# Leaf attention: weight loads and segment clears split into small transfers and moved to the GpSimd queue, and the next-batch transposes and value splits rescheduled through shared helpers

A Trainium2 kernel in raw Bass, reviewed for correctness before it was run.

## The reference

~~~python
import numpy as np
import jax
import jax.numpy as jnp
def _softmax(x, axis=-1):
    return jax.nn.softmax(x, axis=axis)
def _gelu(x):
    return jax.nn.gelu(x, approximate=True)
def _silu(x):
    return jax.nn.silu(x)
def _sigmoid(x):
    return jax.nn.sigmoid(x)
def _layernorm(x, axis=-1, eps=1e-05):
    m = jnp.mean(x, axis=axis, keepdims=True)
    v = jnp.var(x, axis=axis, keepdims=True)
    return (x - m) / jnp.sqrt(v + eps)
def _scatter_add(tgt, idx, src, axis=0):
    return tgt.at[idx].add(src)
def _segment_sum(src, seg, n):
    return jax.ops.segment_sum(src, seg, n)
kernel_name = 'mk_seq_postln_d1_jaxref_r4_fe2dde'
def setup_inputs(seed: int=0):
    np.random.seed(seed)
    _w = jnp.asarray
    def _L0_attn_setup():
        import jax, jax.numpy as jnp
        import numpy as np
        import math
        NUM_HEADS = 16
        ATTN_WIDTH = 64
        key = jax.random.key(seed)
        ks = jax.random.split(key, 5)
        B, S, C, H = (2, 512, 256, 256)
        scale = 0.02
        return {'x': jax.random.normal(ks[0], (B, S, C), dtype=jnp.float32), 'Wq': jax.random.normal(ks[1], (C, H), dtype=jnp.float32) * scale, 'Wk': jax.random.normal(ks[2], (C, H), dtype=jnp.float32) * scale, 'Wv': jax.random.normal(ks[3], (C, H), dtype=jnp.float32) * scale, 'Wo': jax.random.normal(ks[4], (H, C), dtype=jnp.float32) * scale}
    _L0_attn_in = _L0_attn_setup()
    def _L0_ffn_setup():
        import jax, jax.numpy as jnp
        import numpy as np
        LATENT = 256
        LEAF_W = 64
        DEPTH = 4
        N_LEAVES = 2 ** DEPTH
        N_NODES = 2 ** DEPTH - 1
        B, S = (4, 512)
        def _fff_params(key, prefix):
            ks = jax.random.split(key, 4)
            d, h, l, n = (LATENT, LEAF_W, N_LEAVES, N_NODES)
            s_in = 1.0 / np.sqrt(d).astype(np.float32)
            s_h = 1.0 / np.sqrt(h).astype(np.float32)
            return {f'{prefix}_node_w': jax.random.normal(ks[0], (n, d), jnp.float32) * s_in, f'{prefix}_node_b': jax.random.normal(ks[1], (n,), jnp.float32) * s_in, f'{prefix}_w1': jax.random.normal(ks[2], (l, d, h), jnp.float32) * s_in, f'{prefix}_b1': jnp.zeros((l, h), jnp.float32), f'{prefix}_w2': jax.random.normal(ks[3], (l, h, d), jnp.float32) * s_h, f'{prefix}_b2': jnp.zeros((l, d), jnp.float32)}
        def _fff(x, node_w, node_b, w1, b1, w2, b2):
            Bx, Sx, D = x.shape
            xf = x.reshape(-1, D)
            N = xf.shape[0]
            cur = jnp.zeros((N,), jnp.int32)
            for _ in range(DEPTH):
                pw = node_w[cur]
                score = jnp.einsum('nd,nd->n', xf, pw) + node_b[cur]
                cur = 2 * cur + 1 + (score >= 0).astype(jnp.int32)
            leaf = cur - N_NODES
            sel = jax.nn.one_hot(leaf, N_LEAVES, dtype=xf.dtype)
            hidden_all = jax.nn.relu(jnp.einsum('nd,ldh->lnh', xf, w1) + b1[:, None, :])
            hidden = hidden_all * sel.T[:, :, None]
            out = jnp.einsum('lnh,lho->no', hidden, w2) + sel @ b2
            return out.reshape(Bx, Sx, D)
        key = jax.random.key(seed)
        kx, kq, kk, kv = jax.random.split(key, 4)
        inp = {'x': jax.random.normal(kx, (B, S, LATENT), jnp.float32)}
        inp.update(_fff_params(kq, 'q'))
        inp.update(_fff_params(kk, 'k'))
        inp.update(_fff_params(kv, 'v'))
        return inp
    _L0_ffn_in = _L0_ffn_setup()
    _d = {'L0_attn_x': _L0_attn_in['x'], 'L0_attn_Wq': _L0_attn_in['Wq'], 'L0_attn_Wk': _L0_attn_in['Wk'], 'L0_attn_Wv': _L0_attn_in['Wv'], 'L0_attn_Wo': _L0_attn_in['Wo'], 'L0_ffn_q_node_w': _L0_ffn_in['q_node_w'], 'L0_ffn_q_node_b': _L0_ffn_in['q_node_b'], 'L0_ffn_q_w1': _L0_ffn_in['q_w1'], 'L0_ffn_q_b1': _L0_ffn_in['q_b1'], 'L0_ffn_q_w2': _L0_ffn_in['q_w2'], 'L0_ffn_q_b2': _L0_ffn_in['q_b2'], 'L0_ffn_k_node_w': _L0_ffn_in['k_node_w'], 'L0_ffn_k_node_b': _L0_ffn_in['k_node_b'], 'L0_ffn_k_w1': _L0_ffn_in['k_w1'], 'L0_ffn_k_b1': _L0_ffn_in['k_b1'], 'L0_ffn_k_w2': _L0_ffn_in['k_w2'], 'L0_ffn_k_b2': _L0_ffn_in['k_b2'], 'L0_ffn_v_node_w': _L0_ffn_in['v_node_w'], 'L0_ffn_v_node_b': _L0_ffn_in['v_node_b'], 'L0_ffn_v_w1': _L0_ffn_in['v_w1'], 'L0_ffn_v_b1': _L0_ffn_in['v_b1'], 'L0_ffn_v_w2': _L0_ffn_in['v_w2'], 'L0_ffn_v_b2': _L0_ffn_in['v_b2']}
    _x0 = _d['L0_attn_x']
    _d['L0_attn_x'] = jax.random.normal(jax.random.fold_in(jax.random.key(seed), 1), (8, 1024, 256), dtype=_x0.dtype)
    del _x0
    return _d
def reference(L0_attn_x, L0_attn_Wq, L0_attn_Wk, L0_attn_Wv, L0_attn_Wo, L0_ffn_q_node_w, L0_ffn_q_node_b, L0_ffn_q_w1, L0_ffn_q_b1, L0_ffn_q_w2, L0_ffn_q_b2, L0_ffn_k_node_w, L0_ffn_k_node_b, L0_ffn_k_w1, L0_ffn_k_b1, L0_ffn_k_w2, L0_ffn_k_b2, L0_ffn_v_node_w, L0_ffn_v_node_b, L0_ffn_v_w1, L0_ffn_v_b1, L0_ffn_v_w2, L0_ffn_v_b2):
    def _L0_attn_ref(x, Wq, Wk, Wv, Wo):
        import jax, jax.numpy as jnp
        import numpy as np
        import math
        NUM_HEADS = 16
        ATTN_WIDTH = 64
        B, S, C = x.shape
        H = NUM_HEADS
        dh = Wq.shape[1] // H
        def split_heads(t):
            return t.reshape(B, S, H, dh).transpose(0, 2, 1, 3)
        q = split_heads(x @ Wq)
        k = split_heads(x @ Wk)
        v = split_heads(x @ Wv)
        scores = jnp.einsum('bhqd,bhkd->bhqk', q, k) / math.sqrt(dh)
        scores = jnp.exp(scores - jnp.max(scores, axis=-1, keepdims=True))
        i = jnp.arange(S)[:, None]
        j = jnp.arange(S)[None, :]
        d = j - i
        half = ATTN_WIDTH // 2
        mask = (d <= half - 1) & (d >= -half)
        scores = jnp.where(mask, scores, 0.0)
        weights = jax.nn.softmax(scores, axis=-1)
        out = jnp.einsum('bhqk,bhkd->bhqd', weights, v)
        out = out.transpose(0, 2, 1, 3).reshape(B, S, H * dh)
        return out @ Wo
    def _L0_ffn_ref(x, q_node_w, q_node_b, q_w1, q_b1, q_w2, q_b2, k_node_w, k_node_b, k_w1, k_b1, k_w2, k_b2, v_node_w, v_node_b, v_w1, v_b1, v_w2, v_b2):
        import jax, jax.numpy as jnp
        import numpy as np
        LATENT = 256
        LEAF_W = 64
        DEPTH = 4
        N_LEAVES = 2 ** DEPTH
        N_NODES = 2 ** DEPTH - 1
        B, S = (4, 512)
        def _fff_params(key, prefix):
            ks = jax.random.split(key, 4)
            d, h, l, n = (LATENT, LEAF_W, N_LEAVES, N_NODES)
            s_in = 1.0 / np.sqrt(d).astype(np.float32)
            s_h = 1.0 / np.sqrt(h).astype(np.float32)
            return {f'{prefix}_node_w': jax.random.normal(ks[0], (n, d), jnp.float32) * s_in, f'{prefix}_node_b': jax.random.normal(ks[1], (n,), jnp.float32) * s_in, f'{prefix}_w1': jax.random.normal(ks[2], (l, d, h), jnp.float32) * s_in, f'{prefix}_b1': jnp.zeros((l, h), jnp.float32), f'{prefix}_w2': jax.random.normal(ks[3], (l, h, d), jnp.float32) * s_h, f'{prefix}_b2': jnp.zeros((l, d), jnp.float32)}
        def _fff(x, node_w, node_b, w1, b1, w2, b2):
            Bx, Sx, D = x.shape
            xf = x.reshape(-1, D)
            N = xf.shape[0]
            cur = jnp.zeros((N,), jnp.int32)
            for _ in range(DEPTH):
                pw = node_w[cur]
                score = jnp.einsum('nd,nd->n', xf, pw) + node_b[cur]
                cur = 2 * cur + 1 + (score >= 0).astype(jnp.int32)
            leaf = cur - N_NODES
            sel = jax.nn.one_hot(leaf, N_LEAVES, dtype=xf.dtype)
            hidden_all = jax.nn.relu(jnp.einsum('nd,ldh->lnh', xf, w1) + b1[:, None, :])
            hidden = hidden_all * sel.T[:, :, None]
            out = jnp.einsum('lnh,lho->no', hidden, w2) + sel @ b2
            return out.reshape(Bx, Sx, D)
        q = _fff(x, q_node_w, q_node_b, q_w1, q_b1, q_w2, q_b2)
        k = _fff(x, k_node_w, k_node_b, k_w1, k_b1, k_w2, k_b2)
        v = _fff(x, v_node_w, v_node_b, v_w1, v_b1, v_w2, v_b2)
        scale = 1.0 / np.sqrt(LATENT).astype(np.float32)
        attn = jax.nn.softmax(jnp.einsum('bqd,bkd->bqk', q, k) * scale, axis=-1)
        return jnp.einsum('bqk,bkd->bqd', attn, v)
    x = L0_attn_x
    x = _layernorm(x + _L0_attn_ref(x, L0_attn_Wq, L0_attn_Wk, L0_attn_Wv, L0_attn_Wo), axis=-1)
    x = _layernorm(x + _L0_ffn_ref(x, L0_ffn_q_node_w, L0_ffn_q_node_b, L0_ffn_q_w1, L0_ffn_q_b1, L0_ffn_q_w2, L0_ffn_q_b2, L0_ffn_k_node_w, L0_ffn_k_node_b, L0_ffn_k_w1, L0_ffn_k_b1, L0_ffn_k_w2, L0_ffn_k_b2, L0_ffn_v_node_w, L0_ffn_v_node_b, L0_ffn_v_w1, L0_ffn_v_b1, L0_ffn_v_w2, L0_ffn_v_b2), axis=-1)
    return x
_drawn_inputs = setup_inputs
def setup_inputs(seed=0):
    import zlib
    import numpy as np
    out = dict(_drawn_inputs(seed))
    spreads = {'L0_ffn_q_b1': (0.0, 0.8),
     'L0_ffn_q_b2': (0.0, 0.8),
     'L0_ffn_k_b1': (0.0, 0.8),
     'L0_ffn_k_b2': (0.0, 0.8),
     'L0_ffn_v_b1': (0.0, 0.628),
     'L0_ffn_v_b2': (0.0, 0.324)}
    factors = {'L0_attn_Wq': 8.0,
     'L0_attn_Wk': 8.0,
     'L0_attn_Wv': 8.0,
     'L0_attn_Wo': 8.0,
     'L0_ffn_q_node_w': 4.778,
     'L0_ffn_q_node_b': 8.0,
     'L0_ffn_q_w1': 5.577,
     'L0_ffn_q_w2': 4.635,
     'L0_ffn_k_node_w': 4.694,
     'L0_ffn_k_node_b': 8.0,
     'L0_ffn_k_w1': 5.46,
     'L0_ffn_k_w2': 4.635,
     'L0_ffn_v_node_b': 4.153}
    for name, (base, spread) in spreads.items():
        noise = np.random.default_rng([zlib.crc32(name.encode()), seed]).standard_normal(out[name].shape)
        drawn = base * np.exp(spread * noise) if base else spread * noise
        out[name] = jnp.asarray(drawn.astype(out[name].dtype))
    for name, factor in factors.items():
        out[name] = (out[name] * factor).astype(out[name].dtype)
    return out
~~~

## The kernel before

This version passed the check below.

Parts that the change does not touch are left out, as marked.

~~~python
from contextlib import ExitStack
import concourse.bass as bass
from concourse import mybir
from concourse.alu_op_type import AluOpType as ALU
ACT = mybir.ActivationFunctionType
F32 = mybir.dt.float32
F32R = mybir.dt.float32r
BF16 = mybir.dt.bfloat16
P = 128
LN_EPS = 1e-5
B, S, C = 8, 1024, 256
HEADS, DH = 16, 16
WIN = 64
HALO = WIN // 2
QT = S // P
NBLK = S // WIN
GH = 8
DV = DH + 1
XPAD = HALO + S + (P - HALO)
VT = XPAD // P
KPAD = HALO + S + HALO
STEPS = GH * QT
SPLIT_ROWS = 6 * DH
ROWS = SPLIT_ROWS + 3
NETS = 3
LEAVES, LEAF_W = 16, 64
NODES = LEAVES - 1
NODE_PAD = 16
NCOL = NETS * LEAVES
TILE = 256
N_TILES = (B * S + LEAVES * (TILE - 1)) // TILE
TAB = 48
STRIDE = B * S + TILE
SPARE = LEAVES * STRIDE
IN_ROWS = SPARE + TILE
OUT_ROWS = N_TILES * TILE
THRESHOLDS = B * S // TILE
TREE = 8
PICK = 3
SETUP = 4
PIECES = 6
JOBS = {
# ... lines 43 to 45 left out
START = {
# ... lines 47 to 49 left out
MAX_AT = (18, 34, 50, 66)
PROJ = "qkd"
WIN_LAGS = (29, 31)
EXP_LAGS, EXP2_LAG = (30, 32), 33
BASE_LAG = 34
PV_LAGS = (34, 35, 36, 37)
TOTAL_LAG, PAIR_LAG = 38, 39
VALUES_AT = (24, 45)
SUM_COPY_AT = 61
OUTSIDE = -30000.0
STATS_LAGS = 3, 4, 5
SPREAD_AT, NORM_FIRST = 18, 20
NODES_AT = (42, 58, 74, 90)
TREE_AT, SCATTER_AT, SCATTER_EVERY = 27, 60, 4
STACK_INC = 16 * 6
CONSTANTS = 19
# ... lines 66 to 86 left out
ALL_JOBS = "TqkXVSORK"
SPLIT_JOBS = "TqkXR"
def wait(eng, sem, value):
    if isinstance(value, int) and value <= 0:
        return
    eng.wait_ge(sem, value)
def alone(eng):
    eng.nop(nofuse=True)
def reuse(s, banks):
    return banks if s >= banks else next(n for n in range(1, STEPS + 1) if (s - n) % STEPS % banks == s % banks)
def wait_alone(eng, sem, value):
    if not isinstance(value, int) or value > 0:
        eng.wait_ge(sem, value)
        alone(eng)
class Shared:
    def __init__(self, nc, ctx):
        def sb(name, shape, dt=F32):
            return ctx.enter_context(nc.sbuf_tensor(name, shape, dt))
        self.xs = [nc.dram_tensor(f"sorted_x{n}", (IN_ROWS, C), F32).ap() for n in range(NETS)]
# ... lines 106 to 116 left out
    def scatter(self, pool, b, n, t, done):
        where = self.slot[:, b, NETS * t + n:NETS * t + n + 1]
        pool.indirect_dma_start(self.xs[n][:, :], bass.IndirectOffsetOnAxis(ap=where, axis=0),
                                self.y[:, b % 2, t, :], None, bounds_check=IN_ROWS - 1).then_inc(done, 16)
def window_attention(nc, x, w_q, w_k, w_v, w_o, nets, x1, keep):
    with ExitStack() as ctx:
        def sb(name, shape, dt=F32):
            return ctx.enter_context(nc.sbuf_tensor(name, shape, dt))
        def psum(name, shape):
            return ctx.enter_context(nc.psum_tensor(name, shape, F32))
        def sem(name):
            return ctx.enter_context(nc.semaphore(name))
# ... lines 129 to 291 left out
        def _(sp):
# ... lines 293 to 318 left out
            def load_nodes():
                wait_alone(sp, s_nz, 5)
                for n, (node_w, nb, _, _, _, _) in enumerate(nets):
                    sp.dma_start(node_raw[NODE_PAD * n:NODE_PAD * n + NODES, :], node_w).then_inc(s_small, 16)
                    sp.dma_start(node_b[:, n, 0:NODES], nb.partition_broadcast(P)).then_inc(s_small, 16)
            def load_stack(b, g, h):
                u = 2 * b + g
# ... lines 326 to 332 left out
                for parts, stack, cols in ((q_parts, q_stack, slice(0, S)),
# ... lines 334 to 339 left out
                    for i, src in enumerate(sources):
                        sp.dma_start(stack[half * i:half * i + half, h, cols], src).then_inc(s_stack[h], 16)
            def store(b):
                wait_alone(sp, s_norm, QT * (b + 1))
# ... lines 344 to 347 left out
        def _(pool):
# ... lines 349 to 394 left out
            def table(i):
                if i < LEAVES:
                    nc.gpsimd.memset(start_row[:, :, i:i + 1], float(STRIDE * i)).then_inc(s_tables, 1)
                elif i < LEAVES + THRESHOLDS:
                    k = i - LEAVES
                    nc.gpsimd.memset(threshold[:, k:k + 1], float(TILE * k)).then_inc(s_tables, 1)
                elif i < LEAVES + THRESHOLDS + TAB:
                    k = i - LEAVES - THRESHOLDS
                    nc.gpsimd.memset(tile_no[:, k:k + 1], float(k)).then_inc(s_tables, 1)
            def unit(b, g):
                u = 2 * b + g
                for s in range(STEPS):
# ... lines 407 to 439 left out
                    if s == SUM_COPY_AT and g == 0 and 0 <= b < B:
                        pool.wait_ge(s_jdone, before(ALL_JOBS, b, 0, JOBS[0].index("S0")) + 1)
                        wait(pool, s_tot, 2 * GH * b)
                        alone(pool)
# ... lines 444 to 459 left out
            def values(b, g):
                pool.wait_ge(s_jdone, before(ALL_JOBS, b, 0, JOBS[0].index("V4")) + 1)
                wait(pool, s_pv, GH * (2 * b + g - 1))
                alone(pool)
# ... lines 464 to 467 left out
            def pair(b, g, w, p):
                k = 4 * w + p
                pool.wait_ge(s_inv, k + 1)
                if p == 0:
                    wait(pool, s_jdone, before(ALL_JOBS, w // 2, w % 2, JOBS[w % 2].index("T1") + 1))
                t = total[:, p % 2].rearrange("p (a q) d -> p a q d", a=2)
                r = inv[:, p % 2].rearrange("p (a q) -> p a q", a=2).unsqueeze(3).to_broadcast([P, 2, QT, DH])
# ... lines 475 to 478 left out
            def spread(b):
                pool.wait_ge(s_mv, QT * (b + 1))
                alone(pool)
                nc.gpsimd.tensor_scalar(var_eps[:], mean_var[:, :, 1], LN_EPS, None, ALU.add).then_inc(s_veps, 1)
                pool.wait_ge(s_veps, b + 1)
                nc.gpsimd.tensor_tensor(rstd[:], var_eps[:], neg_half[:], ALU.pow).then_inc(s_rstd, 1)
# ... lines 485 to 488 left out
        def _(pe):
            pe.wait_ge(s_const, 3)
            def three(out, l_hi, l_lo, r_hi, r_lo, first, last):
                for n, (l, r) in enumerate(((l_hi, r_hi), (l_lo, r_hi), (l_hi, r_lo))):
                    ins = nc.tensor.matmul(out, l, r, start=first and n == 0, stop=last and n == 2)
# ... lines 494 to 670 left out
        def _(act):
# ... lines 672 to 674 left out
            def job(b, g, j, kind, i):
# ... lines 676 to 687 left out
                if kind == "X":
                    at = HALO + 512 * (i % 2)
                    nc.scalar.activation(xt_hi[:, i // 2, at:at + 512], p_job[:], ACT.Copy).then_inc(s_jact, 1)
                if kind in PROJ:
                    if kind == "q" and i == 0:
# ... lines 693 to 732 left out
            def first_exponential(k, h, half):
                act.wait_ge(s_win if half else s_win0, k + 1)
                if half == 0:
                    wait(act, s_pv, k - 1)
# ... lines 737 to 743 left out
        def _(dve):
# ... lines 745 to 754 left out
            def job(b, g, j, kind, i):
# ... lines 756 to 771 left out
                if kind == "K":
                    r = b - 2
                    known = next_row[(r - 1) % 2][:] if r else start_row[:].rearrange("p n l -> p (n l)")
                    dve.wait_ge(s_tables, LEAVES)
                    wait(dve, s_parts, before(PROJ, b, g, j))
                    nc.vector.tensor_tensor(row.rearrange("p (t n) l -> p t (n l)", n=NETS),
                                            p_job[:, 0:QT * NCOL].rearrange("p (t k) -> p t k", t=QT),
                                            known.unsqueeze(1).to_broadcast([P, QT, NCOL]), ALU.add).then_inc(s_pick, 1)
                    nc.vector.tensor_tensor(next_row[r % 2][:], known, p_job[:, QT * NCOL:(QT + 1) * NCOL],
                                            ALU.add).then_inc(s_jdone, 1)
# ... lines 782 to 820 left out
            def tree(r, k):
# ... lines 822 to 828 left out
                parent, nodes_of, child = ((level1[:], slice(1, 3), level2[:]), (level2[:], slice(3, 7), level3[:]),
                                           (level3[:], slice(7, 15), sel[:, r, 0:QT * NETS, :]))[(k - 1) // 2]
                dve.wait_ge(s_tree, first + 1 + k)
                if k % 2:
                    nc.vector.tensor_tensor(child[:, :, 1::2], parent, go[:, :, nodes_of], ALU.mult).then_inc(s_tree, 1)
# ... lines 834 to 836 left out
            def slots(r, lag):
# ... lines 838 to 840 left out
                if lag == 4:
                    nc.vector.tensor_reduce(slot_f[:, r], row, mybir.AxisListType.X, ALU.add).then_inc(s_pick, 1)
                if lag == 5:
                    nc.vector.tensor_copy(slot[:, r, :], slot_f[:, r]).then_inc(s_slot, 1)
# ... lines 845 to 907 left out
            def totals(b, w, o, h):
# ... lines 909 to 912 left out
                if h == 0 and o == 0:
                    dve.wait_ge(s_jdone, before(ALL_JOBS, w // 2, 0, JOBS[0].index("S0")) + 1)
                if h == 0 and o == 1:
                    dve.wait_ge(s_vsum1, w // 2 + 1)
                bank = p_pv[:, 0:2 * QT * DV].rearrange("p (q n d) -> p q n d", n=2, d=DV)
                for n in (0, 1):
                    rows = slice(64 * n, 64 * n + 64)
                    ins = nc.vector.tensor_tensor(total[rows, h // 2 % 2, QT * (h % 2):QT * (h % 2) + QT, :],
                                                  bank[rows, :, n, :],
                                                  v_sum[o][rows, h, :].unsqueeze(1).to_broadcast([64, QT, DV]),
                                                  ALU.add)
                ins.then_inc(s_tot, 1)
            batches(unit)
ITEMS = [(n, i) for n in range(NETS) for i in range(N_TILES)]
LAST = len(ITEMS)
STEPS2 = B * QT
QK_JOBS = 8
QK_FIRST = 2 * N_TILES + 12
QK_EVERY = 4
X_TILES = 6
Y_TILES = 3
LEAD = 4
GROUP = 16
def leaf_attention(nc, x1, nets, out, keep):
    with ExitStack() as ctx:
        def sb(name, shape, dt=F32):
            return ctx.enter_context(nc.sbuf_tensor(name, shape, dt))
        def psum(name, shape):
            return ctx.enter_context(nc.psum_tensor(name, shape, F32))
        def sem(name):
            return ctx.enter_context(nc.semaphore(name))
        xs = keep.xs
        ys = [nc.dram_tensor(f"sorted_y{n}", (OUT_ROWS, C), F32).ap() for n in range(NETS)]
        SLOT = 69632
        batch_arena = keep.y_at
        assert nc.sbuf_base == batch_arena + 16384
        sb("batch_rest", [P, 16384 // 4])
        arena = (nc.sbuf_base + 31) // 32 * 32
        sb("weights_arena", [P, 2 * SLOT // 4])
        def at(name, offset, shape, dt=F32):
            return nc.alloc_sbuf_tensor_at(name, shape, dt, offset=offset)
        w1 = [at(f"w1_{i}", arena + SLOT * i, [P, LEAVES, 5, LEAF_W], F32R) for i in (0, 1)]
        w2 = [at(f"w2_{i}", arena + SLOT * i + 20480, [P, 2, LEAVES, C], F32R) for i in (0, 1)]
        b2 = [at(f"b2_{i}", arena + SLOT * i + 53248, [P, LEAVES * C]) for i in (0, 1)]
        raw = [at(f"raw{i}", arena + SLOT * (1 - i), [P, NETS, QT, C]) for i in (0, 1)]
        qk_hi = [at(f"qk_hi{i}", arena + SLOT * (1 - i) + 24576, [P, 2, 2, S], F32R) for i in (0, 1)]
        qk_lo = [at(f"qk_lo{i}", arena + SLOT * (1 - i) + 40960, [P, 2, 2, S], F32R) for i in (0, 1)]
        pt_hi = at("pt_hi", arena + 57344, [P, 2, QT, P], F32R)
        pt_lo = at("pt_lo", arena + SLOT + 57344, [P, 2, QT, P], F32R)
# ... lines 962 to 1059 left out
        TAB_ZERO = 2
        TAB_NET = [TAB_ZERO + 10 + 8 * (n + 1) for n in range(NETS)]
        def batch_rows(t, b):
            return t[b].rearrange("(t p) c -> p t c", p=P)
        def tile_rows(t, g):
            return t[g // QT, P * (g % QT):P * (g % QT) + P, :]
        def loaded(eng, table, first, count, top_value):
            _, values = nc.values_load_multi_w_load_instructions(
                table[0:1, first:first + count], [eng], min_val=0, max_val=top_value,
                skip_runtime_bounds_check_because="the tables are clamped to these bounds where they are made")
            return values
        def leaf_of(eng, values, n, i):
            if i % GROUP == 0:
                values[n] = loaded(eng, tile_leaf[:, n], i, GROUP, LEAVES - 1)
            return values[n][i % GROUP]
        def weight_piece(n, k):
            s = n % 2
            if k < 2:
                return w1[s][:, :, k, :], w1[s][:, :, 2 + k, :]
            ls = slice(4 * (k - 2), 4 * (k - 2) + 4)
            return w2[s][:, 0, ls, :], w2[s][:, 1, ls, :]
        def late_piece(j):
            n, k = (1, j - 16) if j < N_TILES else (2, j - N_TILES - 16)
            return (n, k // 4) if k >= 0 and k % 4 == 0 and k // 4 < PIECES else None
        def early_job(j):
            k = j - QK_FIRST
            return k // QK_EVERY if k >= 0 and k % QK_EVERY == 0 and k // QK_EVERY < QK_JOBS else None
        def all_stored(eng, n):
            for i in range(3):
                eng.wait_ge(s_ys[i], 16 * len([j for j in range(N_TILES * (n + 1)) if j % 3 == i]))
        def job_part(b, r):
            net, i = r // 4, r % 4
            return net, 2 * i, slice(TILE * i, TILE * i + TILE)
        @block.sync
        def _(sp):
            sp.wait_ge(s_set, SETUP)
            def weights(n):
                _, _, a1, c1, a2, c2 = nets[n]
                s = n % 2
                for c in (0, 1):
                    sp.dma_start(w1[s][:, :, 2 + c, :].bitcast(F32),
                                 a1[:, P * c:P * c + P, :].rearrange("l p h -> p l h")).then_inc(s_wl[n], 16)
                for half in (0, 1):
                    sp.dma_start(w2[s][64 * half:64 * half + 64, 1].bitcast(F32),
                                 a2.rearrange("l h c -> h l c")).then_inc(s_wl[n], 16)
                for r in (0, 32):
                    sp.dma_start(w1[s][r:r + 1, :, 4, :].bitcast(F32), c1.unsqueeze(0)).then_inc(s_wl[n], 16)
                sp.dma_start(b2[s][:], c2.rearrange("l c -> (l c)").partition_broadcast(P)).then_inc(s_wl[n], 16)
            weights(0)
            for n in range(NETS):
                sp.dma_start(xs[n][SPARE:SPARE + TILE, :].rearrange("(p j) c -> p j c", p=P),
                             zeros[:]).then_inc(s_spare, 16)
            def clear_ends(n, first, count):
                for at_row in loaded(mybir.EngineType.SP, zero_at, LEAVES * n + first, count, SPARE - TILE):
                    sp.dma_start(xs[n][bass.ds(at_row, TILE), :].rearrange("(p j) c -> p j c", p=P),
                                 zeros[:]).then_inc(s_zero[n], 16)
            sp.wait_ge(s_tab, TAB_ZERO)
            for q in range(4):
                clear_ends(0, 4 * q, 4)
            in_rows = {}
            for j in range(LAST + LEAD):
                if j < LAST:
                    n, i = ITEMS[j]
                    if i == 0:
                        sp.wait_ge(s_tab, TAB_NET[n])
                        sp.wait_ge(s_scat[n], 16 * QT)
                        sp.wait_ge(s_zero[n], 16 * LEAVES)
                        sp.wait_ge(s_spare, 16 * NETS)
                    if i % GROUP == 0:
                        in_rows[n] = loaded(mybir.EngineType.SP, tile_in[:, n], i, GROUP, SPARE)
                    wait(sp, s_ft, j - X_TILES + 1)
                    sp.dma_start(xr[:, j % X_TILES], xs[n][bass.ds(in_rows[n][i % GROUP], TILE), :]
                                 .rearrange("(p j) c -> p j c", p=P)).then_inc(s_xl[j % X_TILES], 16)
                    if j == X_TILES - 1:
                        weights(1)
                    if n == 0 and i % 4 == 2 and X_TILES <= i < 34 + X_TILES - 2:
                        q = (i - X_TILES) // 4
                        clear_ends(1 + q // 4, 4 * (q % 4), 4)
                if j >= LEAD:
                    n, i = ITEMS[j - LEAD]
                    if n == 0 and i == N_TILES - 1:
                        sp.wait_ge(s_ev, N_TILES)
                        weights(2)
            all_stored(sp, 2)
            for g in range(STEPS2 + 2):
                if g < STEPS2:
                    wait(sp, s_store[g % 4], 16 * (g // 4))
                    sp.dma_start(y[:, g % 4], tile_rows(x1, g)).then_inc(s_res[g % 4], 16)
                if g >= 2:
                    sp.wait_ge(s_norm, g - 1)
                    sp.dma_start(tile_rows(out, g - 2), y[:, (g - 2) % 4]).then_inc(s_store[(g - 2) % 4], 16)
            for i in range(4):
                sp.wait_ge(s_store[i], 16 * STEPS2 // 4)
        @block.gpsimd
        def _(pool):
            for i in (0, 1):
                nc.gpsimd.memset(w1[i][:, :, 4, :].bitcast(F32), 0.0).then_inc(s_set, 1)
            nc.gpsimd.memset(zeros[:], 0.0).then_inc(s_set, 1)
            nc.gpsimd.memset(neg_half[:], -0.5).then_inc(s_set, 1)
            for n in range(NETS):
                for t in range(QT):
                    keep.scatter(pool, B - 1, n, t, s_scat[n])
            def gather(b, n, t):
                where = place[:, b, NETS * t + n:NETS * t + n + 1]
                done = s_gq[b % 2] if n < 2 else s_gv[b % 2]
                pool.indirect_dma_start(raw[b % 2][:, n, t, :], None, ys[n][:, :],
                                        bass.IndirectOffsetOnAxis(ap=where, axis=0),
                                        bounds_check=OUT_ROWS - 1).then_inc(done, 16)
            pool.wait_ge(s_place, B)
            all_stored(pool, 1)
            for n in (0, 1):
                for t in range(QT):
                    gather(0, n, t)
            all_stored(pool, 2)
            for t in range(QT):
                gather(0, 2, t)
            for n in range(NETS):
                for t in range(QT):
# ... lines 1178 to 1194 left out
        def _(pe):
            def three(out_, l_hi, l_lo, r_hi, r_lo, first, last):
                for n, (l, r) in enumerate(((l_hi, r_hi), (l_lo, r_hi), (l_hi, r_lo))):
                    ins = nc.tensor.matmul(out_, l, r, start=first and n == 0, stop=last and n == 2)
                return ins
            leaves = {}
            def tile_transposes(j):
                pe.wait_ge(s_xl[j % X_TILES], 16 * (j // X_TILES + 1))
                wait(pe, s_flo, j - 1)
                for c in (0, 1):
# ... lines 1205 to 1220 left out
            def second_layer(j):
                n, i = ITEMS[j]
                leaf = leaf_of(mybir.EngineType.PE, leaves, n, i)
                if i == 0:
                    pe.wait_ge(s_wlo[n], PIECES)
                pe.wait_ge(s_hlo, j + 1)
                wait(pe, s_ev, j - 1)
                w = [w2[n % 2][:, k].rearrange("p l c -> p (l c)")[:, bass.ds(leaf * C, C)] for k in (0, 1)]
                for t in (0, 1):
# ... lines 1230 to 1233 left out
                ins.then_inc(s_l2, 1)
            def qk_transposes(b, r):
                net, t0, _ = job_part(b, r)
                k = QK_JOBS * b + r
# ... lines 1238 to 1244 left out
                ins.then_inc(s_qt, 1)
            pe.wait_ge(s_tab, TAB_NET[0])
            tile_transposes(0)
            tile_transposes(1)
            first_layer(0)
            for j in range(LAST):
                if ITEMS[j][1] == 0:
                    pe.wait_ge(s_tab, TAB_NET[ITEMS[j][0]])
                if j + 2 < LAST:
                    tile_transposes(j + 2)
# ... lines 1255 to 1259 left out
            def scores(g):
# ... lines 1261 to 1263 left out
                if g < 2:
                    pe.wait_ge(s_ev, LAST)
                wait(pe, s_ex, g - 1)
                q = slice(P * k, P * k + P)
# ... lines 1268 to 1283 left out
            def weighted_values(g):
                b = g // QT
                pe.wait_ge(s_plo, 2 * (g + 1))
                if g % QT == 0:
                    pe.wait_ge(s_vlo, 2 * (b + 1))
                wait(pe, s_y, g)
                for t in range(QT):
                    ins = three(p_out[:, 0:C], pt_hi[:, g % 2, t, :], pt_lo[:, g % 2, t, :],
                                val_hi[b % 2][:, t, :], val_lo[b % 2][:, t, :], t == 0, t == QT - 1)
                ins.then_inc(s_av, 1)
            for g in range(STEPS2 + 2):
                if g < STEPS2:
                    scores(g)
                if 1 <= g <= STEPS2:
                    transposes(g - 1)
                if g // QT + 1 < B:
                    qk_transposes(g // QT + 1, g % QT)
                if g >= 2:
                    weighted_values(g - 2)
        @block.scalar
        def _(act):
            act.wait_ge(s_set, SETUP)
            def piece(n, k):
                act.wait_ge(s_wl[n], 16 * 7)
                hi, lo = weight_piece(n, k)
                nc.scalar.activation(hi, lo.bitcast(F32), ACT.Copy).then_inc(s_whi[n], 1)
                if k < 4:
                    ls = slice(4 * k, 4 * k + 4)
                    if k:
                        act.wait_ge(s_blo[n], k)
                    elif n:
                        act.wait_ge(s_blo[n - 1], 4)
                    nc.scalar.activation(b1_hi[32:33], w1[n % 2][32:33, ls, 4, :].bitcast(F32),
                                         ACT.Copy).then_inc(s_bhi[n], 1)
                    nc.scalar.activation(w1[n % 2][0:1, ls, 4, :], w1[n % 2][0:1, ls, 4, :].bitcast(F32),
                                         ACT.Copy).then_inc(s_bhi[n], 1)
            for k in range(PIECES):
                piece(0, k)
            leaves = {}
# ... lines 1323 to 1327 left out
            def stage(j):
                n, i = ITEMS[j]
                leaf = leaf_of(mybir.EngineType.Activation, leaves, n, i)
                wait(act, s_l1, j - 1)
                flat = w1[n % 2][:].rearrange("p l k h -> p (l k h)").bitcast(F32)
# ... lines 1333 to 1335 left out
            def hidden(j):
                act.wait_ge(s_l1, j + 1)
                wait(act, s_l2, j - 1)
                nc.scalar.activation(hid[0:LEAF_W, j % 2], p_hid[j % 2][0:LEAF_W], ACT.Relu).then_inc(s_hhi, 1)
            def qk_part(b, r):
                net, _, cols = job_part(b, r)
                act.wait_ge(s_qt, QK_JOBS * b + r + 1)
                if r == 0 and b >= 2:
                    act.wait_ge(s_sc, QT * (b - 1))
                if r == 0 and b == 1:
                    act.wait_ge(s_ev, LAST)
                nc.scalar.activation(qk_hi[b % 2][:, net, :, cols], p_qk[:].rearrange("p (c n) -> p c n", c=2),
                                     ACT.Copy).then_inc(s_qhi, 1)
            def val_part(b, half):
                act.wait_ge(s_gv[b % 2], 16 * QT * (b // 2 + 1))
                if b >= 2:
# ... lines 1352 to 1354 left out
            def store(j):
                n, i = ITEMS[j]
                act.wait_ge(s_ev, j + 1)
                act.dma_start(ys[n][TILE * i:TILE * i + TILE, :].rearrange("(p j) c -> p j c", p=P),
                              yo[:, j % Y_TILES]).then_inc(s_ys[j % Y_TILES], 16)
            act.wait_ge(s_tab, TAB_NET[0])
            act.wait_ge(s_wlo[0], PIECES)
            act.wait_ge(s_blo[0], 4)
            stage(0)
# ... lines 1364 to 1367 left out
            for j in range(LAST):
                if j + 2 < LAST:
                    n, i = ITEMS[j + 2]
                    if i == 0:
                        act.wait_ge(s_tab, TAB_NET[n])
                        act.wait_ge(s_wlo[n], PIECES)
                        act.wait_ge(s_blo[n], 4)
                    stage(j + 2)
# ... lines 1376 to 1378 left out
                if j >= 1:
                    store(j - 1)
                if late_piece(j) is not None:
                    piece(*late_piece(j))
                if early_job(j) is not None:
                    qk_part(0, early_job(j))
            store(LAST - 1)
            for half in (0, 1):
                val_part(0, half)
            all_stored(act, 2)
            for g in range(STEPS2 + 2):
                if 1 <= g <= STEPS2:
                    for j in (0, 1):
                        act.wait_ge(s_tr, 2 * (g - 1) + j + 1)
                        if j == 0:
                            wait(act, s_av, g - 2)
                        nc.scalar.activation(pt_hi[:, (g - 1) % 2, 4 * j:4 * j + 4, :].rearrange("p k q -> p (k q)"),
                                             p_one[j][:], ACT.Copy).then_inc(s_phi, 1)
                if g < STEPS2:
                    act.wait_ge(s_ntop, g + 1)
                    wait(act, s_inv, g - 1)
                    wait(act, s_tr, 2 * (g - 1))
                    nc.scalar.activation(probs[:, g % 2], p_pair[g % 2][:], ACT.Exp,
                                         bias=neg_top[:, g % 2:g % 2 + 1], scale=C ** -0.5,
                                         accum_out=mass[:, g % 2:g % 2 + 1]).then_inc(s_ex, 1)
                b, k = g // QT, g % QT
                if b + 1 < B:
                    qk_part(b + 1, k)
                    if k in (3, 5):
                        val_part(b + 1, k // 4)
        @block.vector
        def _(dve):
            dve.wait_ge(s_set, SETUP)
            nc.vector.memset(ones_r[:].bitcast(F32), 1.0).then_inc(s_ones, 1)
            def piece(n, k):
                dve.wait_ge(s_whi[n], k + 1)
                hi, lo = weight_piece(n, k)
                nc.vector.tensor_tensor(lo, lo.bitcast(F32), hi.bitcast(F32), ALU.subtract).then_inc(s_wlo[n], 1)
                if k < 4:
                    ls = slice(4 * k, 4 * k + 4)
                    dve.wait_ge(s_bhi[n], 2 * k + 2)
                    nc.vector.tensor_tensor(w1[n % 2][32:33, ls, 4, :], w1[n % 2][32:33, ls, 4, :].bitcast(F32),
                                            b1_hi[32:33].bitcast(F32), ALU.subtract).then_inc(s_blo[n], 1)
            done = 0
            def step(ins):
                nonlocal done
                done += 1
                ins.then_inc(s_tab, 1)
                dve.wait_ge(s_tab, done)
            step(nc.vector.tensor_tensor(cnt[:], next_row[:], start_row[:].rearrange("p n l -> p (n l)"), ALU.subtract))
            step(nc.vector.tensor_copy(zero_at[:], next_row[0:1]))
            step(nc.vector.tensor_tensor(above[:], cnt[:].unsqueeze(2).to_broadcast([P, NCOL, THRESHOLDS]),
                                         threshold[:].unsqueeze(1).to_broadcast([P, NCOL, THRESHOLDS]), ALU.is_gt))
            step(nc.vector.tensor_reduce(n_tiles[:].rearrange("p n l -> p (n l)"), above[:],
                                         mybir.AxisListType.X, ALU.add))
# ... lines 1434 to 1462 left out
            def places(b):
# ... lines 1464 to 1471 left out
                place_step(nc.vector.tensor_tensor(row[:].rearrange("p (t n) l -> p t (n l)", n=NETS), chosen,
                                                   shift[:].unsqueeze(1).to_broadcast([P, QT, NCOL]), ALU.mult))
                place_step(nc.vector.tensor_reduce(place_f[:], row[:], mybir.AxisListType.X, ALU.add))
                place_step(nc.vector.tensor_tensor(place_f[:], place_f[:], slot_f[:, b], ALU.add))
                nc.vector.tensor_copy(place[:, b, :], place_f[:]).then_inc(s_place, 1)
            leaves = {}
            def tile_lo(j):
                dve.wait_ge(s_fhi, j + 1)
                nc.vector.tensor_tensor(xt2_lo[:, j % 2].rearrange("p c n -> p (c n)"), p_one[j % 2][:],
                                        xt2_hi[:, j % 2].rearrange("p c n -> p (c n)").bitcast(F32),
                                        ALU.subtract).then_inc(s_flo, 1)
            def hidden(j):
                dve.wait_ge(s_hhi, j + 1)
                rows = slice(0, LEAF_W)
                nc.vector.scalar_tensor_tensor(hid[LEAF_W:P, j % 2], p_hid[j % 2][rows], 0.0,
                                               hid[rows, j % 2].bitcast(F32), ALU.max,
                                               ALU.subtract).then_inc(s_hlo, 1)
            def evacuate(j):
                n, i = ITEMS[j]
                leaf = leaf_of(mybir.EngineType.DVE, leaves, n, i)
                if i == 0:
                    dve.wait_ge(s_wl[n], 16 * 7)
                dve.wait_ge(s_l2, j + 1)
                wait(dve, s_ys[j % 3], 16 * (j // 3))
                nc.vector.tensor_tensor(yo[:, j % 3], p_y[j % 2].rearrange("p (t c) -> p t c", t=2),
                                        b2[n % 2][:, bass.ds(leaf * C, C)].unsqueeze(1).to_broadcast([P, 2, C]),
                                        ALU.add).then_inc(s_ev, 1)
            def qk_part(b, r):
                net, _, cols = job_part(b, r)
                dve.wait_ge(s_qhi, QK_JOBS * b + r + 1)
                nc.vector.tensor_tensor(qk_lo[b % 2][:, net, :, cols], p_qk[:].rearrange("p (c n) -> p c n", c=2),
                                        qk_hi[b % 2][:, net, :, cols].bitcast(F32), ALU.subtract).then_inc(s_qlo, 1)
            def val_part(b, half):
                dve.wait_ge(s_vhi, 2 * b + half + 1)
                ts = slice(4 * half, 4 * half + 4)
                nc.vector.tensor_tensor(val_lo[b % 2][:, ts], raw[b % 2][:, 2, ts], val_hi[b % 2][:, ts].bitcast(F32),
                                        ALU.subtract).then_inc(s_vlo, 1)
            tile_lo(0)
            tile_lo(1)
            hidden(0)
            for j in range(LAST):
                if j + 2 < LAST:
                    tile_lo(j + 2)
                if j + 1 < LAST:
                    hidden(j + 1)
                evacuate(j)
# ... lines 1518 to 1523 left out
            for half in (0, 1):
                val_part(0, half)
            def normalise(g):
                dve.wait_ge(s_rstd, g + 1)
                nc.vector.tensor_scalar(y[:, g % 4], y[:, g % 4], mean_var[:, g % 2, 0:1], rstd[:, g % 2:g % 2 + 1],
                                        ALU.subtract, ALU.mult).then_inc(s_norm, 1)
            for g in range(STEPS2 + 3):
                if 1 <= g <= STEPS2:
                    dve.wait_ge(s_ex, g)
                    nc.vector.reciprocal(inv_mass[:, (g - 1) % 2:(g - 1) % 2 + 1],
                                         mass[:, (g - 1) % 2:(g - 1) % 2 + 1]).then_inc(s_inv, 1)
                if g < STEPS2:
                    dve.wait_ge(s_sc, g + 1)
                    nc.vector.tensor_reduce(top[:, g % 2:g % 2 + 1], p_pair[g % 2][:],
                                            mybir.AxisListType.X, ALU.max).then_inc(s_top, 1)
                    dve.wait_ge(s_top, g + 1)
                    nc.vector.tensor_scalar(neg_top[:, g % 2:g % 2 + 1], top[:, g % 2:g % 2 + 1],
                                            -(C ** -0.5), None, ALU.mult).then_inc(s_ntop, 1)
                if 1 <= g <= STEPS2:
                    for j in (0, 1):
                        hi, lo = (v[:, (g - 1) % 2, 4 * j:4 * j + 4, :].rearrange("p k q -> p (k q)")
                                  for v in (pt_hi, pt_lo))
                        dve.wait_ge(s_phi, 2 * (g - 1) + j + 1)
                        nc.vector.tensor_tensor(lo, p_one[j][:], hi.bitcast(F32), ALU.subtract).then_inc(s_plo, 1)
                b, k = g // QT, g % QT
                if b + 1 < B:
                    qk_part(b + 1, k)
                    if k in (3, 5):
                        val_part(b + 1, k // 4)
                if 2 <= g < STEPS2 + 2:
                    q = g - 2
                    dve.wait_ge(s_av, q + 1)
                    dve.wait_ge(s_res[q % 4], 16 * (q // 4 + 1))
                    dve.wait_ge(s_inv, q + 1)
                    nc.vector.scalar_tensor_tensor(y[:, q % 4], p_out[:, 0:C], inv_mass[:, q % 2:q % 2 + 1],
                                                   y[:, q % 4], ALU.mult, ALU.add).then_inc(s_y, 1)
                    dve.wait_ge(s_y, q + 1)
                    nc.vector.bn_stats(stats[:, q % 2], y[:, q % 4]).then_inc(s_stats, 1)
                    dve.wait_ge(s_stats, q + 1)
                    alone(dve)
                    nc.vector.bn_aggr(mean_var[:, q % 2], stats[:, q % 2]).then_inc(s_mv, 1)
                if g >= 3:
                    normalise(g - 3)
_IN1 = ["L0_attn_x", "L0_attn_Wq", "L0_attn_Wk", "L0_attn_Wv", "L0_attn_Wo"]
_IN2 = [f"L0_ffn_{n}_{w}" for n in "qkv" for w in ("node_w", "node_b", "w1", "b1", "w2", "b2")]
def kernel(**inputs):
    import numpy as np
# ... lines 1571 to 1574 left out
    for name in _IN1 + _IN2:
        a = np.ascontiguousarray(inputs[name])
        arrays[f"in_{name}"] = a
        aps[name] = nc.dram_tensor(f"in_{name}", a.shape, mybir.dt.from_np(a.dtype), kind="ExternalInput").ap()
    x1 = nc.dram_tensor("x1", (B, S, C), F32).ap()
    out = nc.dram_tensor("out_0", (B, S, C), F32, kind="ExternalOutput").ap()
# ... lines 1581 to 1587 left out
~~~

## The change

The change takes the large weight loads and the clears for the second and third nets off the sync queue. It cuts each net's weights into 20 smaller transfers and issues one transfer or clear from GpSimd per evacuated tile, so the activation tile loads on the sync queue are not held up. In the attention loop, the jobs that prepare batch 1 move to the second half of batch 0, two per step, which gives their gathers time to land. `next_jobs` and `value_halves` give TensorE, ScalarE and VectorE one common schedule.

~~~diff
--- before.py
+++ after.py
@@ -932,8 +932,9 @@
 X_TILES = 6
 Y_TILES = 3
 LEAD = 4
 GROUP = 16
+TRANSFERS = 20
 def leaf_attention(nc, x1, nets, out, keep):
     with ExitStack() as ctx:
         def sb(name, shape, dt=F32):
             return ctx.enter_context(nc.sbuf_tensor(name, shape, dt))
@@ -1077,48 +1078,73 @@
             if k < 2:
                 return w1[s][:, :, k, :], w1[s][:, :, 2 + k, :]
             ls = slice(4 * (k - 2), 4 * (k - 2) + 4)
             return w2[s][:, 0, ls, :], w2[s][:, 1, ls, :]
+        def weight_transfer(eng, n, k):
+            _, _, a1, c1, a2, c2 = nets[n]
+            s = n % 2
+            if k < 2:
+                dst, src = w1[s][:, :, 2 + k, :].bitcast(F32), a1[:, P * k:P * k + P, :].rearrange("l p h -> p l h")
+            elif k < 4:
+                r = 32 * (k - 2)
+                dst, src = w1[s][r:r + 1, :, 4, :].bitcast(F32), c1.unsqueeze(0)
+            elif k < 12:
+                half, ls = (k - 4) // 4, slice(4 * (k % 4), 4 * (k % 4) + 4)
+                dst = w2[s][64 * half:64 * half + 64, 1, ls].bitcast(F32)
+                src = a2[ls].rearrange("l h c -> h l c")
+            else:
+                ls = slice(2 * (k - 12), 2 * (k - 12) + 2)
+                dst = b2[s][:, C * ls.start:C * ls.stop]
+                src = c2[ls].rearrange("l c -> (l c)").partition_broadcast(P)
+            eng.dma_start(dst, src).then_inc(s_wl[n], 16)
+        def clear_end(eng, n, at_row):
+            eng.dma_start(xs[n][bass.ds(at_row, TILE), :].rearrange("(p j) c -> p j c", p=P),
+                          zeros[:]).then_inc(s_zero[n], 16)
+        def spread_out(j):
+            if j < TRANSFERS:
+                return "weights", 1, j
+            if j < TRANSFERS + 2 * LEAVES:
+                return "clear", 1 + (j - TRANSFERS) // LEAVES, (j - TRANSFERS) % LEAVES
+            if j < 2 * TRANSFERS + 2 * LEAVES:
+                return "weights", 2, j - TRANSFERS - 2 * LEAVES
+            return None
         def late_piece(j):
-            n, k = (1, j - 16) if j < N_TILES else (2, j - N_TILES - 16)
-            return (n, k // 4) if k >= 0 and k % 4 == 0 and k // 4 < PIECES else None
+            n, k = (1, j - 24) if j < N_TILES else (2, j - N_TILES - 28)
+            return (n, k // 3) if k >= 0 and k % 3 == 0 and k // 3 < PIECES else None
         def early_job(j):
             k = j - QK_FIRST
             return k // QK_EVERY if k >= 0 and k % QK_EVERY == 0 and k // QK_EVERY < QK_JOBS else None
         def all_stored(eng, n):
             for i in range(3):
                 eng.wait_ge(s_ys[i], 16 * len([j for j in range(N_TILES * (n + 1)) if j % 3 == i]))
+        def next_jobs(g):
+            b, k = g // QT, g % QT
+            if b + 1 == B:
+                return []
+            if b == 0:
+                return [] if k < QT // 2 else [2 * k - QT, 2 * k - QT + 1]
+            return [k]
+        def value_halves(g):
+            b, k = g // QT, g % QT
+            at = (5, 7) if b == 0 else (3, 5)
+            return [at.index(k)] if b + 1 < B and k in at else []
         def job_part(b, r):
             net, i = r // 4, r % 4
             return net, 2 * i, slice(TILE * i, TILE * i + TILE)
         @block.sync
         def _(sp):
             sp.wait_ge(s_set, SETUP)
-            def weights(n):
-                _, _, a1, c1, a2, c2 = nets[n]
-                s = n % 2
-                for c in (0, 1):
-                    sp.dma_start(w1[s][:, :, 2 + c, :].bitcast(F32),
-                                 a1[:, P * c:P * c + P, :].rearrange("l p h -> p l h")).then_inc(s_wl[n], 16)
-                for half in (0, 1):
-                    sp.dma_start(w2[s][64 * half:64 * half + 64, 1].bitcast(F32),
-                                 a2.rearrange("l h c -> h l c")).then_inc(s_wl[n], 16)
-                for r in (0, 32):
-                    sp.dma_start(w1[s][r:r + 1, :, 4, :].bitcast(F32), c1.unsqueeze(0)).then_inc(s_wl[n], 16)
-                sp.dma_start(b2[s][:], c2.rearrange("l c -> (l c)").partition_broadcast(P)).then_inc(s_wl[n], 16)
-            weights(0)
+            for k in range(TRANSFERS):
+                weight_transfer(sp, 0, k)
             for n in range(NETS):
                 sp.dma_start(xs[n][SPARE:SPARE + TILE, :].rearrange("(p j) c -> p j c", p=P),
                              zeros[:]).then_inc(s_spare, 16)
-            def clear_ends(n, first, count):
-                for at_row in loaded(mybir.EngineType.SP, zero_at, LEAVES * n + first, count, SPARE - TILE):
-                    sp.dma_start(xs[n][bass.ds(at_row, TILE), :].rearrange("(p j) c -> p j c", p=P),
-                                 zeros[:]).then_inc(s_zero[n], 16)
             sp.wait_ge(s_tab, TAB_ZERO)
             for q in range(4):
-                clear_ends(0, 4 * q, 4)
+                for at_row in loaded(mybir.EngineType.SP, zero_at, 4 * q, 4, SPARE - TILE):
+                    clear_end(sp, 0, at_row)
             in_rows = {}
-            for j in range(LAST + LEAD):
+            for j in range(LAST):
                 if j < LAST:
                     n, i = ITEMS[j]
                     if i == 0:
                         sp.wait_ge(s_tab, TAB_NET[n])
@@ -1129,18 +1155,8 @@
                         in_rows[n] = loaded(mybir.EngineType.SP, tile_in[:, n], i, GROUP, SPARE)
                     wait(sp, s_ft, j - X_TILES + 1)
                     sp.dma_start(xr[:, j % X_TILES], xs[n][bass.ds(in_rows[n][i % GROUP], TILE), :]
                                  .rearrange("(p j) c -> p j c", p=P)).then_inc(s_xl[j % X_TILES], 16)
-                    if j == X_TILES - 1:
-                        weights(1)
-                    if n == 0 and i % 4 == 2 and X_TILES <= i < 34 + X_TILES - 2:
-                        q = (i - X_TILES) // 4
-                        clear_ends(1 + q // 4, 4 * (q % 4), 4)
-                if j >= LEAD:
-                    n, i = ITEMS[j - LEAD]
-                    if n == 0 and i == N_TILES - 1:
-                        sp.wait_ge(s_ev, N_TILES)
-                        weights(2)
             all_stored(sp, 2)
             for g in range(STEPS2 + 2):
                 if g < STEPS2:
                     wait(sp, s_store[g % 4], 16 * (g // 4))
@@ -1158,8 +1174,19 @@
             nc.gpsimd.memset(neg_half[:], -0.5).then_inc(s_set, 1)
             for n in range(NETS):
                 for t in range(QT):
                     keep.scatter(pool, B - 1, n, t, s_scat[n])
+            pool.wait_ge(s_tab, TAB_ZERO)
+            for j in range(2 * TRANSFERS + 2 * LEAVES):
+                pool.wait_ge(s_ev, j + 1)
+                alone(pool)
+                for kind, n, k in [spread_out(j)] if spread_out(j) else []:
+                    if kind == "weights":
+                        weight_transfer(pool, n, k)
+                    else:
+                        if k % 4 == 0:
+                            ends = loaded(mybir.EngineType.Pool, zero_at, LEAVES * n + k, 4, SPARE - TILE)
+                        clear_end(pool, n, ends[k % 4])
             def gather(b, n, t):
                 where = place[:, b, NETS * t + n:NETS * t + n + 1]
                 done = s_gq[b % 2] if n < 2 else s_gv[b % 2]
                 pool.indirect_dma_start(raw[b % 2][:, n, t, :], None, ys[n][:, :],
@@ -1295,17 +1322,19 @@
                 if g < STEPS2:
                     scores(g)
                 if 1 <= g <= STEPS2:
                     transposes(g - 1)
-                if g // QT + 1 < B:
-                    qk_transposes(g // QT + 1, g % QT)
+                for r in next_jobs(g)[:1]:
+                    qk_transposes(g // QT + 1, r)
                 if g >= 2:
                     weighted_values(g - 2)
+                for r in next_jobs(g)[1:]:
+                    qk_transposes(g // QT + 1, r)
         @block.scalar
         def _(act):
             act.wait_ge(s_set, SETUP)
             def piece(n, k):
-                act.wait_ge(s_wl[n], 16 * 7)
+                act.wait_ge(s_wl[n], 16 * TRANSFERS)
                 hi, lo = weight_piece(n, k)
                 nc.scalar.activation(hi, lo.bitcast(F32), ACT.Copy).then_inc(s_whi[n], 1)
                 if k < 4:
                     ls = slice(4 * k, 4 * k + 4)
@@ -1400,13 +1429,12 @@
                     wait(act, s_tr, 2 * (g - 1))
                     nc.scalar.activation(probs[:, g % 2], p_pair[g % 2][:], ACT.Exp,
                                          bias=neg_top[:, g % 2:g % 2 + 1], scale=C ** -0.5,
                                          accum_out=mass[:, g % 2:g % 2 + 1]).then_inc(s_ex, 1)
-                b, k = g // QT, g % QT
-                if b + 1 < B:
-                    qk_part(b + 1, k)
-                    if k in (3, 5):
-                        val_part(b + 1, k // 4)
+                for r in next_jobs(g):
+                    qk_part(g // QT + 1, r)
+                for half in value_halves(g):
+                    val_part(g // QT + 1, half)
         @block.vector
         def _(dve):
             dve.wait_ge(s_set, SETUP)
             nc.vector.memset(ones_r[:].bitcast(F32), 1.0).then_inc(s_ones, 1)
@@ -1489,9 +1517,9 @@
             def evacuate(j):
                 n, i = ITEMS[j]
                 leaf = leaf_of(mybir.EngineType.DVE, leaves, n, i)
                 if i == 0:
-                    dve.wait_ge(s_wl[n], 16 * 7)
+                    dve.wait_ge(s_wl[n], 16 * TRANSFERS)
                 dve.wait_ge(s_l2, j + 1)
                 wait(dve, s_ys[j % 3], 16 * (j // 3))
                 nc.vector.tensor_tensor(yo[:, j % 3], p_y[j % 2].rearrange("p (t c) -> p t c", t=2),
                                         b2[n % 2][:, bass.ds(leaf * C, C)].unsqueeze(1).to_broadcast([P, 2, C]),
@@ -1544,13 +1572,12 @@
                         hi, lo = (v[:, (g - 1) % 2, 4 * j:4 * j + 4, :].rearrange("p k q -> p (k q)")
                                   for v in (pt_hi, pt_lo))
                         dve.wait_ge(s_phi, 2 * (g - 1) + j + 1)
                         nc.vector.tensor_tensor(lo, p_one[j][:], hi.bitcast(F32), ALU.subtract).then_inc(s_plo, 1)
-                b, k = g // QT, g % QT
-                if b + 1 < B:
-                    qk_part(b + 1, k)
-                    if k in (3, 5):
-                        val_part(b + 1, k // 4)
+                for r in next_jobs(g):
+                    qk_part(g // QT + 1, r)
+                for half in value_halves(g):
+                    val_part(g // QT + 1, half)
                 if 2 <= g < STEPS2 + 2:
                     q = g - 2
                     dve.wait_ge(s_av, q + 1)
                     dve.wait_ge(s_res[q % 4], 16 * (q // 4 + 1))
~~~

## The check

The check is the build for the chip, then a run in the instruction-level simulator with its race detector on. The run must end, and the outputs must be finite and agree with the reference within bounds. The ways it can end:

A. it passes
B. a data race: two accesses to the same memory (SBUF, PSUM or DRAM) that nothing orders, a PSUM bank conflict among them
C. a semaphore race: a wait that different increments can meet, or an increment or clear that is not ordered with a wait and can change what the wait sees
D. deadlock or hang: instructions wait on each other for ever, whether the build finds the cycle, the simulator stops, or the run times out
E. NaN or inf turns up in an output or on the way
F. wrong values: finite, but they differ from the reference by more than the check allows
G. a read of memory that was never written or still holds another tile's data, or an access out of bounds
H. the build refuses the kernel: no space, an operand or instruction that the hardware rules do not allow, or a check of the builder such as low-precision accumulation
I. the chip stops the program with an error

## The review, before the run

Constants: `N_TILES` = 12272 // 256 = 47, `LAST` = 141, `QT` = 8, `B` = 8, `STEPS2` = 64.

**Weight transfers.** k = 0–1 loads w1, 2–3 the biases, 4–11 w2 (two halves of four leaf groups), 12–19 b2 (two leaves each). That is 20 DMAs and 320 increments. Both waits ask for `16 * TRANSFERS`, the full count. Shapes agree: [128,16,64], [1,16,64], [64,4,256], [128,512]. All are F32 to F32, so nothing casts.

**Slot reuse.** Net 2 reuses slot 0. Its first transfer is at j = 52, behind `pool.wait_ge(s_ev, j + 1)`, so s_ev ≥ 53. Net 0 is finished at 47. Safe.

**Bias memset against bias DMA, now both from GpSimd.** GpSimd waits for `s_tab` ≥ `TAB_ZERO`, and VectorE raises that only after `dve.wait_ge(s_set, SETUP)`. Ordered.

**Pieces.** Net 1's are at j = 24, 27, …, 39, and its last transfer needs s_ev ≥ 20. Net 2's are at j = 75, …, 90, and its last transfer needs s_ev ≥ 72. ScalarE has already passed `store(j - 1)`, which waits for s_ev ≥ j. No cycle. `stage(47)` and `stage(94)` are issued at j = 45 and 92, after the pieces.

**Clears.** Net 1's are at j = 20–35 and net 2's at 36–51, with 16 increments of 16 each. The sync engine waits for 256 at j = 47 and 94. `ends` is reloaded whenever k % 4 == 0, and `zero_at` is ready at s_tab = 2. Safe.

**Batch 1 jobs.** Steps 4–7 issue (0,1), (2,3), (4,5), (6,7). TensorE puts the second transpose after `weighted_values(g - 2)`, which needs s_y ≥ g − 2 from VectorE's previous step. ScalarE and VectorE take both jobs in the same order. No cycle. The value halves at k = 5 and 7 precede their use at g = 10.

**The tail of the attention loop deserves the least trust.** TensorE and ScalarE run `range(STEPS2 + 2)`, VectorE runs `range(STEPS2 + 3)`. The old guard was `if b + 1 < B`. The new one in `next_jobs` is:

`if b + 1 == B: return []`

At g = 56–63, b = 7 and the list is empty, as intended. At g = 64, b = 64 // 8 = 8 and b + 1 = 9. That is not 8, so the test fails, b is not 0, and `return [k]` gives [0]. At g = 65 it gives [1], and VectorE at g = 66 gets [2]. `value_halves` kept `b + 1 < B`, so only the query/key jobs leak.

The leaked job is for batch 9. ScalarE runs `qk_part(9, 0)` and executes `act.wait_ge(s_qt, QK_JOBS * b + r + 1)` = 8·9 + 0 + 1 = 73. Real jobs give 8 batches × 8 = 64 increments of s_qt. Even if TensorE completed both leaked `qk_transposes`, the total would be 66. ScalarE never passes.

VectorE at g = 64 then reaches `dve.wait_ge(s_qhi, QK_JOBS * b + r + 1)`, also 73, against at most 64. That stands before the residual add of q = 62 and before `normalise(61)`. s_norm therefore stops at 61 (normalise 0–60). The sync engine's `sp.wait_ge(s_norm, g - 1)` for output tile 61 asks for 62 and never returns.

The waits inside `qk_transposes` are not shown, but they cannot rescue this. No other code shown raises s_qt or s_qhi, and the excess jobs skip batch 8's numbers, so the targets are out of reach. Indices use `b % 2`, so batch 9 builds without an index error.

An earlier race would pre-empt this, since the stall comes at the very end, but none was found in the transferred queue work. The remaining build risk is small: register loads and register-addressed DMAs on GpSimd.

Chances: A 2%, B 3%, C 1%, D 90%, E 0%, F 1%, G 1%, H 2%, I 0%.

Forecast: D

## The result

The version deadlocked.

~~~text
DeadlockException: Deadlock detected!
simulate(): machine quiescent with 6 timeline(s) still parked — deadlock:
  core 0 I-28032: parked on SemWait { wait: SyncWait { sync_type: semaphore, id: 236, ant_name: Some("out_ready"), wait_mode: sem_ge_imm, wait_value: Some(62), wait_reg: None }, receive_overhead_ns: 0 }
  core 0 I-29442: parked on SemWait { wait: SyncWait { sync_type: semaphore, id: 233, ant_name: Some("mean_var2_ready"), wait_mode: sem_ge_imm, wait_value: Some(63), wait_reg: None }, receive_overhead_ns: 8 }
  core 0 I-38035: parked on SemWait { wait: SyncWait { sync_type: semaphore, id: 210, ant_name: Some("queries_keys_gathered1"), wait_mode: sem_ge_imm, wait_value: Some(1280), wait_reg: None }, receive_overhead_ns: 12 }
  core 0 I-41480: parked on SemWait { wait: SyncWait { sync_type: semaphore, id: 213, ant_name: Some("queries_keys_transposed"), wait_mode: sem_ge_imm, wait_value: Some(73), wait_reg: None }, receive_overhead_ns: 4 }
  core 0 I-45294: parked on SemWait { wait: SyncWait { sync_type: semaphore, id: 214, ant_name: Some("queries_keys_hi"), wait_mode: sem_ge_imm, wait_value: Some(73), wait_reg: None }, receive_overhead_ns: 7 }
  core 0 I-45297: parked on DeviceAcquire { device: Engine { engine: DVE, component: WAIT_STAGE }, role: OTHER, parts: DeviceParts { mask: 65535, mode: 0 } }
  Core 0: DVE is stuck at I-45294 (TensorTensor, kernel.py:1530): queries_keys_hi (Sem214) is 64 and must be >= 73. ACT I-41481 (Activation, kernel.py:1376) would add 1, but comes 1 instruction after I-41480, where ACT is stuck; 1 more instruction would add to it. What has yet to be added would bring it only to 66.
  Core 0: PE is stuck at I-38035 (EventSemaphore, just before kernel.py:1270): queries_keys_gathered1 (Sem210) is 1024 and must be >= 1280. Everything found on this core that adds to it has run; PL I-29321 (DMACopy, kernel.py:1192) is the last in program order.
  Core 0: ACT is stuck at I-41480 (EventSemaphore, just before kernel.py:1376): queries_keys_transposed (Sem213) is 64 and must be >= 73. PE I-38039 (Matmult, kernel.py:1270) would add 1, but comes 4 instructions after I-38035, where PE is stuck; 1 more instruction would add to it. What has yet to be added would bring it only to 66.
  Core 0: PL is stuck at I-29442 (EventSemaphore, just before kernel.py:1216): mean_var2_ready (Sem233) is 62 and must be >= 63. DVE I-45303 (BNStatsAggregate, kernel.py:1591) would add 1, but comes 5 instructions after I-45294, where DVE is stuck; 1 more instruction would add to it.
[cut]
~~~

## The repair

A later version passed the same check. Against the failing version:

~~~diff
--- before.py
+++ after.py
@@ -1112,19 +1112,19 @@
             return (n, k // 3) if k >= 0 and k % 3 == 0 and k // 3 < PIECES else None
         def early_job(j):
             k = j - QK_FIRST
             return k // QK_EVERY if k >= 0 and k % QK_EVERY == 0 and k // QK_EVERY < QK_JOBS else None
         def all_stored(eng, n):
             for i in range(3):
                 eng.wait_ge(s_ys[i], 16 * len([j for j in range(N_TILES * (n + 1)) if j % 3 == i]))
         def next_jobs(g):
             b, k = g // QT, g % QT
-            if b + 1 == B:
+            if b + 1 >= B:
                 return []
             if b == 0:
                 return [] if k < QT // 2 else [2 * k - QT, 2 * k - QT + 1]
             return [k]
         def value_halves(g):
             b, k = g // QT, g % QT
             at = (5, 7) if b == 0 else (3, 5)
             return [at.index(k)] if b + 1 < B and k in at else []
         def job_part(b, r):
~~~

## Why

The fault is the guard in the new `next_jobs`: `if b + 1 == B:`. The code it replaced asked `if g // QT + 1 < B:` on TensorE and `if b + 1 < B:` on ScalarE and VectorE. The two forms agree only while b is at most 7.

The attention loops do not stop there. With `STEPS2` = 64 and `QT` = 8, TensorE and ScalarE run `for g in range(STEPS2 + 2):`, so g reaches 65. VectorE runs `for g in range(STEPS2 + 3):`, so g reaches 66. At g = 64, `b` is 8 and b + 1 is 9. The equality fails, `b == 0` fails too, and `return [k]` gives [0]. Three engines thereby get a job for batch 9, which does not exist. `value_halves` kept `b + 1 < B` and leaks nothing.

The engines stop as follows, each placed in code order at the g that the wait value fixes.

- TensorE, g = 64: after `transposes(63)` it enters `qk_transposes(9, 0)`, ahead of `weighted_values(62)`. It waits for `queries_keys_gathered1` ≥ 1280. The wait line is among those left out, but 1280 is five times the 256 that one batch's 16 gathers add. The odd batches are 1, 3, 5 and 7, which add 4 × 256 = 1024. The tool says that everything found that adds to it has run.
- ScalarE, g = 64: `act.wait_ge(s_qt, QK_JOBS * b + r + 1)` asks for 8·9 + 0 + 1 = 73. Eight batches of eight jobs give 64.
- VectorE, g = 64: `dve.wait_ge(s_qhi, QK_JOBS * b + r + 1)` asks for 73, again against 64.

This is not a closed ring of waits. VectorE waits for ScalarE and ScalarE for TensorE, but each wait is also out of reach by count. The two leaked steps on TensorE and ScalarE (g = 64 and 65) would add 2, hence the tool's "What has yet to be added would bring it only to 66".

The other waiters stand behind VectorE. In VectorE's g = 64 step, `qk_part(9, 0)` precedes `bn_aggr` for q = 62 and `normalise(61)`. GpSimd therefore waits for `mean_var2_ready` ≥ 63 and finds 62. The sync engine, at its g = 63, waits on `sp.wait_ge(s_norm, g - 1)`, which is 62. Only `normalise(0)` to `normalise(60)` have run, so output tile 61 is not stored. The sixth parked entry is on VectorE's own wait stage and shows no further semaphore.

The repair changes one line, `if b + 1 >= B:`. At g = 64, 65 and 66 the list is now empty for whichever of the three engines reaches that step, as under the old guards. The batch 9 jobs are no longer issued, so this is a cure; no wait was lowered and no check avoided. The repaired version keeps the 20 weight transfers, the clears on GpSimd, the new `late_piece` timing and the doubled batch 1 jobs. It passed, so none of these caused the failure.

The evidence does not settle how far a version with only one of the three waits satisfied would run (not run). By the counts, the other two would still block.

## On a chip

It would hang on the chip as well, since the three waits ask for counts that the program's increments do not reach; the code and the tool's counts show this, and no chip run is shown. The Trainium skill's page Debugging Trainium Hangs lists unsatisfiable semaphore waits as a cause of hangs, which end in an execution timeout.

## The review in hindsight

The review was right. The deciding step was to evaluate the new guard at the drain steps beyond the last batch: "At g = 64, b = 64 // 8 = 8 and b + 1 = 9. That is not 8, so the test fails". It got there by comparing the loop bounds `range(STEPS2 + 2)` and `range(STEPS2 + 3)` with the range over which the equality behaves like the old `<`.

It then turned the leaked job into counts, 73 against 64 or at most 66. The tool reported the same numbers, and the same 62 for the sync engine's wait on `s_norm`.

TensorE's own stop, at 1280 gathered increments, lay in lines left out. The review rightly said those waits could not rescue the run. It also cleared the transfers, the clears and the batch 1 schedule by counting and by following the waits, and the repaired version, which keeps all of them, passed. No real flaw stands out.

## What to carry to other kernels

When a guard moves into a shared helper, evaluate it at every trip of every caller's loop, including the extra drain trips of a software pipeline. An equality against the last batch is not the same test as `<` once the index runs past it. Then compare the largest value each wait can ask for with the sum of all that the program adds to that semaphore, counting what each DMA adds. An at-least wait for more than that sum does not return once it is reached, whatever the order of the engines. A target within the sum still has to be checked for order.
